# A change to a kernel

A Trainium2 kernel in raw Bass. Each change is traced through the code before it is run; then its result is given, and at the end why.

## The inputs

The reference program's inputs, by name, type and shape:

~~~text
x: float32 [12500, 32]
src: int32 [200000]
dst: int32 [200000]
edge_attr_10: float32 [200000, 10]
edge_attr_3: float32 [200000, 3]
edge_weight: float32 [200000]
L0_gnn_W1: float32 [10, 16]
L0_gnn_W2: float32 [16, 896]
L1_gnn_attn_w: float32 [64]
~~~

## The kernel

This version passes the check below. Parts that the changes do not touch are left out, as marked.

~~~python
import concourse.bass as bass
from concourse import mybir
from contextlib import ExitStack
def gnn_resnorm_kernel(nc, x, src, dst, emb, vec, weight, W1, W2, attn, out):
    f32 = mybir.dt.float32
    f32r = mybir.dt.float32r
    i32 = mybir.dt.int32
    ALU = mybir.AluOpType
    ACT = mybir.ActivationFunctionType
    AX = mybir.AxisListType
    N, DIM = x.shape
    E = src.shape[0]
    NEMB, HID = W1.shape
    P = 125
    PG = 128
    PS = 112
    EP = E // P
    NP = N // P
    assert P * EP == E and P * NP == N
    C = 40
    PAIRS = EP // (2 * C)
    GT = 4
    GW = GT * P
    GC = C // GT
    G2 = 2 * GC
    PW = 2 * GT
    PC = C // PW
    RING = 2 * PC
    NPIECES = EP // PW
    MO = 8
    NO = 6
    NOUT = NO * MO
    KF = 32
# ... lines 34 to 36 left out
    NQ = 4
# ... lines 38 to 42 left out
    NSB = E // SB
# ... lines 44 to 69 left out
    with ctx:
        def sb(name, shape, dt=f32):
            return ctx.enter_context(nc.sbuf_tensor(name, shape, dt))
        def sem(name):
            return ctx.enter_context(nc.semaphore(name))
# ... lines 75 to 79 left out
        sd_d = dram("sd_d", (E, 1))
        dir_d = dram("dir_d", (E, 3))
        keep_d = dram("keep_d", (E,))
        y0_d = dram("y0_d", (E + PAD, DIM))
        y1_d = dram("y1_d", (E + PAD, R1))
        tab_d = dram("tab_d", (N, DIM + 1))
        xp_d = dram("xp_d", (N, DIM))
        sdt_d = dram("sdt_d", (N, 1))
        sel_d = dram("sel_d", (2, 2 * PAIRS * XC, P))
# ... lines 89 to 95 stand in the diff
        startf = sb("startf", [P, NP])
        empty = sb("empty", [P, NP])
        first_i = sb("first_i", [PG, NP], i32)
        last_i = sb("last_i", [PG, NP], i32)
        head_i = sb("head_i", [P, 1], i32)
        fix_i = sb("fix_i", [P, 1], i32)
        headf = sb("headf", [P, 1])
        tailf = sb("tailf", [P, 1])
        hx_keep = sb("hx_keep", [P, DIM])
        tail1 = sb("tail1", [P, R1])
        hsd = sb("hsd", [P, 1])
        link = sb("link", [P, P])
        linkT = sb("linkT", [P, P])
        iot = sb("iot", [P, NG4])
        G_ps = [ctx.enter_context(nc.psum_tensor(f"G_ps{i}", [128, 1024], f32)) for i in range(2)]
        T_ps = [ctx.enter_context(nc.psum_tensor(f"T_ps{i}", [128, 512], f32)) for i in range(2)]
        R_ps = ctx.enter_context(nc.psum_tensor("R_ps", [128, 512], f32))
        Y_ps = ctx.enter_context(nc.psum_tensor("Y_ps", [128, 512], f32))
        src_i = sb("src_i", [PG, EP], i32)
        idx = sb("idx", [PG, RING * PW], i32)
        edge = sb("edge", [PG, RING * PW * EW])
        edge_c = edge[:, :].rearrange("p (c f) -> p c f", f=EW)
        all_sems = {}
        def S(name):
            if name not in all_sems:
                all_sems[name] = sem(name)
            return all_sems[name]
        with ExitStack() as st:
            def sbt(name, shape, dt=f32):
                return st.enter_context(nc.sbuf_tensor(name, shape, dt))
# ... lines 126 to 148 left out
            w2x = sbt("w2x", [HID, NR * MO * NQ * KF])
# ... lines 150 to 160 left out
            NSEL = 2 * PAIRS * XC
            SELB = NSEL // 4
# ... lines 163 to 165 left out
            with nc.Block() as block:
                @block.sync
                def _(sp):
# ... lines 169 to 180 left out
                    for row, k0, k1 in ((2 * KF + 8, 0, 8), (2 * KF + 24, 8, NEMB)):
                        sp.dma_start(w1x[row:row + k1 - k0, :].rearrange("k (w j) -> k w j", j=HID),
                                     W1[k0:k1, :].rearrange("k (w j) -> k w j", w=1).broadcast_to([k1 - k0, MO, HID])).then_inc(S("a_w1"), 16)
# ... lines 184 to 201 left out
                def _(pool):
# ... lines 203 to 208 left out
                    nc.gpsimd.memset(ident[:, :], 0.0).then_inc(S("a_id"), 1)
                    pool.wait_ge(S("a_id"), 1)
                    nc.gpsimd.affine_select(out=ident[:, :], in_=ident[:, :], compare_op=ALU.not_equal, fill=1.0, base=0,
                                            pattern=[[-1, 128]], channel_multiplier=1).then_inc(S("a_id"), 1)
                    nc.gpsimd.iota(node_i[:, :], [[1, NP]], base=0, channel_multiplier=NP).then_inc(S("a_iota"), 1)
                    nc.gpsimd.iota(part_i[:, :], [[0, 1]], base=0, channel_multiplier=1).then_inc(S("a_iota"), 1)
                    nc.gpsimd.iota(iot_i[:, :], [[128, NG4]], base=0, channel_multiplier=1).then_inc(S("a_iota"), 1)
                    nc.gpsimd.memset(red[:, :], 0.0).then_inc(S("a_red"), 1)
                    pool.wait_ge(S("a_red"), 1)
# ... lines 218 to 224 stand in the diff
                        nc.gpsimd.affine_select(out=blk, in_=blk, compare_op=ALU.is_ge, fill=0.0, base=0,
                                                pattern=[[-HID, MO]], channel_multiplier=1).then_inc(S("a_red"), 1)
                        pool.wait_ge(S("a_red"), 3 * i + 3)
                        nc.gpsimd.affine_select(out=blk, in_=blk, compare_op=ALU.is_ge, fill=0.0, base=HID - 1,
                                                pattern=[[HID, MO]], channel_multiplier=-1).then_inc(S("a_red"), 1)
                    pool.wait_ge(S("a_tab"), 32)
                    pool.wait_ge(S("a_head"), 1)
                    nc.gpsimd.indirect_dma_start(out=hx_keep[:, :], out_offset=None, in_=xp_d,
                                                 in_offset=bass.IndirectOffsetOnAxis(head_i[:, :], 0)).then_inc(S("a_hx"), 16)
                    pool.wait_ge(S("a_src"), 32)
                    def early(i):
                        for c in range(i * PW, (i + 1) * PW):
# ... lines 237 to 266 left out
                def _(dve):
# ... lines 268 to 278 left out
                    V.tensor_tensor(blkbuf[0:P, 0:NSB].rearrange("p (j q) -> p j q", q=P),
                                    ident[0:P, 0:P].rearrange("p (j q) -> p j q", j=1).broadcast_to([P, SPP, P]),
# ... lines 281 to 285 left out
                    step(V.tensor_scalar(diag[:, :], ident[0:P, 0:P], headf[:, :], None, ALU.mult))
# ... lines 287 to 314 left out
                    V.tensor_scalar(link[:, :], R_ps[0:P, 0:P], tailf[:, :], None, ALU.is_equal).then_inc(S("a_link0"), 2)
# ... lines 316 to 336 left out
                    w2v = w2s[:, :].rearrange("j (i d u w) -> j i w d u", i=7, d=2, w=MO)
                    w2o = w2x[:, :].rearrange("j (i w q d k u) -> j i w q d k u", i=NR, w=MO, q=NQ, d=2, k=2)
                    wrv = wr[:, :].rearrange("j (w d u) -> j w d u", w=MO, d=2)
# ... lines 340 to 358 left out
                    V.tensor_copy(linkT[:, :], Y_ps[0:P, 0:P])
# ... lines 360 to 380 left out
                def _(act):
# ... lines 382 to 397 left out
                    for a in range(2):
                        act.wait_ge(S("a_selp"), a + 1)
                        nc.scalar.activation(selT[a][:, :], T_ps[a][0:SELB, 0:4 * P], ACT.Copy).then_inc(S("a_selt"), 1)
                @block.tensor
                def _(pe):
# ... lines 403 to 405 left out
                    for a in range(2):
                        last = nc.tensor.matmul(G_ps[0][0:P, a * 512:a * 512 + NSB // 2], ones[0:P, 0:P], blkbuf[0:P, a * NSB // 2:(a + 1) * NSB // 2], start=True, stop=True)
                    last.then_inc(S("a_hrow"), 1)
                    pe.wait_ge(S("a_diag"), 2)
                    nc.tensor.matmul(R_ps[0:P, 0:P], ones[0:P, 0:P], diag[:, :], start=True, stop=True).then_inc(S("a_hrow"), 1)
                    pe.wait_ge(S("a_w2x"), 9)
                    for o in range(NR * MO):
                        last = nc.tensor.transpose(G_ps[0][:, o * HID:(o + 1) * HID], w2x[:, o * 128:(o + 1) * 128], ident[0:HID, 0:HID])
                    last.then_inc(S("a_wt"), 1)
                    pe.wait_ge(S("a_link"), 1)
                    nc.tensor.transpose(Y_ps[0:P, 0:P], link[:, :], ident[0:P, 0:P]).then_inc(S("a_linkT"), 1)
                    pe.wait_ge(S("a_sel"), 2)
                    for a in range(2):
                        for b in range(4):
                            last = nc.tensor.transpose(T_ps[a][0:SELB, b * P:(b + 1) * P], (psel, ksel)[a][:, b * SELB:(b + 1) * SELB], ident[0:P, 0:P])
                        last.then_inc(S("a_selp"), 1)
        with ExitStack() as st:
            def sbt(name, shape, dt=f32):
                return st.enter_context(nc.sbuf_tensor(name, shape, dt))
            def two(name, w, dt=f32):
                return [sbt(f"{name}_{h}", [P, w], dt) for h in range(2)]
            C1 = C + 1
            HW = NQ * KF
            xv = two("xv", C * DIM)
            xt = sbt("xt", [P, DIM * C1])
            ds = two("ds", DIM * C1)
            em = two("em", C * NEMB)
            dr = two("dr", C * 3)
            kp = two("kp", 8 * C1)
            drp = two("drp", C * 3)
            kpp = two("kpp", 8 * C1)
            nmp = two("nmp", C)
            tmp = sbt("tmp", [P, PW * 2 * 24])
# ... lines 439 to 446 stand in the diff
            th = sbt("th", [P, PW * 16])
            pa = sbt("pa", [P, PW * 24])
            pb = sbt("pb", [P, PW * 24])
            pg = sbt("pg", [P, PW * MO])
            NPC = DIM // 8
            NG = EP // GT
            NCH = 2 * PAIRS
            def slot(s):
                return edge_c[0:P, s * PW:(s + 1) * PW, :]
# ... lines 456 to 461 left out
            pav = pa[:, :].rearrange("p (c w a) -> p c w a", w=MO, a=3)
            pbv = pb[:, :].rearrange("p (c w a) -> p c w a", w=MO, a=3)
            pgv = pg[:, :].rearrange("p (c w) -> p c w", w=MO)
            cols = lambda a: a[:, :].rearrange("p (f c) -> p c f", c=C1)
            def some(n):
                return not isinstance(n, int) or n > 0
            def later(n):
                return not isinstance(n, int) or n > 1
            with nc.Block() as block:
                @block.sync
                def _(sp):
# ... lines 473 to 475 left out
                    def load(ch, h):
                        if later(ch):
                            hold(S("b_al"), ch * PC - PC)
                            hold(S("b_em"), ch * 2 - 2)
                            hold(S("b_sp"), ch * NPC - NPC)
                            hold(S("b_fs"), ch * NPC - NPC)
                        by_rows(sp, xv[h][:, :], xd_d.rearrange("(p c) f -> p (c f)", c=EP)[:, bass.ds(ch * C * DIM, C * DIM)], S(f"b_ld{h}"))
                        by_rows(sp, em[h][:, :], emb.rearrange("(p c) f -> p (c f)", c=EP)[:, bass.ds(ch * C * NEMB, C * NEMB)], S(f"b_ld{h}"))
                        by_rows(sp, dr[h][:, :], dir_d.rearrange("(p c) f -> p (c f)", c=EP)[:, bass.ds(ch * C * 3, C * 3)], S(f"b_ld{h}"))
                        by_rows(sp, kp[h][:, :].rearrange("p (a c) -> p a c", c=C1)[:, :, 1:],
                                edges(keep_d, 1)[:, bass.ds(ch * C, C)].rearrange("p (a c) -> p a c", a=1).broadcast_to([P, 8, C]), S(f"b_ld{h}"))
                    def load_post(ch, h, t):
                        if later(ch):
                            hold(S(f"b_z{h}"), t * NPC)
# ... lines 490 to 493 left out
                    def store(ch):
                        hold(S("b_zr"), ch * NPC + NPC)
                        by_rows(sp, y0_d[0:E, :].rearrange("(p c) f -> p (c f)", c=EP)[:, bass.ds(ch * C * DIM, C * DIM)], zr[:, :], S("b_st"))
                    def turn(t, first=False, last=False):
                        for h in range(2):
                            ch = t * 2 + h
                            if not last:
                                load(ch + 2, h)
                            if not (first and h == 0) and not (last and h == 1):
                                load_post(ch + 1, 1 - h, t + h)
                            if not (first and h == 0):
# ... lines 505 to 508 left out
                    turn(0, first=True)
                    with sp.Fori(1, PAIRS - 1) as t:
                        turn(t)
                    turn(PAIRS - 1, last=True)
# ... lines 513 to 515 left out
                def _(pool):
# ... lines 517 to 519 left out
                    def pace(p, c):
                        if c == 0:
                            hold(S("b_hi"), p * 3 + 3)
                        if c == 2 and (not isinstance(p, int) or p > 2):
                            hold(S("b_gs"), p * 2 - 4)
                        if c == 5 and some(p):
                            hold(S("b_mul"), p * 6 - 4)
                    def turn(t):
                        fixed = isinstance(t, int)
                        for s in range(RING):
                            p = t * RING + s
                            for c in range(PW):
                                pace(p, c)
                                i = s * PW + c
                                if c == 0 and not fixed:
                                    nc.gpsimd.tensor_copy(idx[:, i:i + PW], src_i[:, bass.ds((p + RING) * PW, PW)]).then_inc(S("b_ix"), 1)
                                    hold(S("b_ix"), p - RING + 1)
                                col = src_i[:, (p + RING) * PW + c:(p + RING) * PW + c + 1] if fixed else idx[:, i:i + 1]
                                nc.gpsimd.indirect_dma_start(out=edge_c[:, i, 8:8 + DIM], out_offset=None, in_=xp_d,
                                                             in_offset=bass.IndirectOffsetOnAxis(col, 0)).then_inc(S(f"b_gx{s}"), 16)
                    for i in range(EARLY * PW, RING * PW):
                        nc.gpsimd.indirect_dma_start(out=edge_c[:, i, 8:8 + DIM], out_offset=None, in_=xp_d,
                                                     in_offset=bass.IndirectOffsetOnAxis(src_i[:, i:i + 1], 0)).then_inc(S(f"b_gx{i // PW}"), 16)
                    turn(0)
                    with pool.Fori(1, PAIRS - 1) as t:
                        turn(t)
                @block.scalar
                def _(act):
# ... lines 548 to 556 stand in the diff
                        if later(ch):
                            act.wait_ge(S("b_hi"), ch * PC * 3 - PC * 3)
                        ev = em[h][:, :].rearrange("p (c f) -> p c f", f=NEMB)
                        A.activation(half(h)[:, :, 40:48], ev[:, :, 0:8], ACT.Copy).then_inc(S("b_em"), 1)
# ... lines 561 to 579 stand in the diff
                    def out_of_T(n, k):
                        act.wait_ge(S("b_T"), n + 1)
                        if later(n):
                            act.wait_ge(S("b_G"), n * 2 - 2)
# ... lines 584 to 610 stand in the diff
                                if gc in (3, 4):
                                    place_dst(2 * gc - 6, ch + 1, 1 - h)
                                    place_dst(2 * gc - 5, ch + 1, 1 - h)
# ... lines 614 to 628 stand in the diff
                    for i in range(NPC):
                        spread(i, 0, 0, 0)
                    place_emb(0, 0, 0)
                    for i in range(NPC):
                        place_dst(i, 0, 0)
                    for p in range(2):
                        high(p, p, 0)
                    for i in range(NPC):
                        spread(i, 1, 1, 0)
                    out_of_T(0, 0)
                    relu(0, 0)
                    out_of_T(1, 1)
                    turn(0, first=True)
# ... lines 642 to 648 stand in the diff
                @block.tensor
                def _(pe):
                    Tn = nc.tensor
                    def transposes(n, g, p):
                        if g % 2 == 0:
                            pe.wait_ge(S("b_hi"), p * 3 + 3)
# ... lines 655 to 661 stand in the diff
                        rows = slice(q * KF, (q + 1) * KF)
                        return Tn.matmul(G_ps[pair][:, a * 512:a * 512 + GW], wst[rows, r * 128:(r + 1) * 128], FT[k][rows, :], start=True, stop=True)
                    def round1(n, k):
                        pe.wait_ge(S("b_FT"), n + 1)
                        if some(n):
                            pe.wait_ge(S("b_mul"), n * 3)
                        product(k, 0, 0, 0, 0)
                        product(k, 0, 1, 0, 1)
                        product(k, 0, 2, 1, 1)
                        product(k, 0, 3, 1, 0).then_inc(S("b_G"), 1)
                    def round2(n, k):
                        pe.wait_ge(S("b_mul"), n * 3 + 1)
                        product(k, 1, 0, 0, 0)
                        product(k, 1, 1, 0, 1).then_inc(S("b_G"), 1)
                    def hidden(n, k):
                        pe.wait_ge(S("b_FT"), n + 1)
# ... lines 678 to 715 stand in the diff
                    turn(0, first=True)
# ... lines 717 to 725 stand in the diff
                    def carry_x(ch, h):
                        dve.wait_ge(S("b_fs"), ch * NPC)
                        V.tensor_copy(cols(xt)[:, 0, :], cols(ds[1 - h])[:, C, :]).then_inc(S("b_cx"), 1)
                    def fill(i, ch, h):
                        dve.wait_ge(S("b_sp"), ch * NPC + i + 1)
                        if i == 0:
                            dve.wait_ge(S("b_cx"), ch + 1)
                            if later(ch):
                                dve.wait_ge(S("b_dc"), ch * NPC - NPC)
                        part = slice(i * 8 * C1, (i + 1) * 8 * C1)
                        V.tensor_tensor_scan(out=ds[h][:, part], data0=kp[h][:, :], data1=xt[:, part],
# ... lines 737 to 746 stand in the diff
                            ev = slot(s)[:, :, d * SD + 16:d * SD + 40].rearrange("p c (a u) -> p c a u", a=3)
                            last = V.tensor_tensor(tmp[:, :].rearrange("p (c d a u) -> p c d a u", d=2, a=3, u=8)[:, :, d], ev, nv, ALU.mult)
                        last.then_inc(S("b_tv"), 1)
                    def along(p, s):
# ... lines 751 to 766 stand in the diff
                        nrm = nmp[h][:, c0:c0 + PW].rearrange("p (c w) -> p c w", w=1).broadcast_to([P, PW, MO])
                        ov = cols(O[h])[:, 1 + c0:1 + c0 + PW, :]
                        if i == 0:
                            if q == 0:
                                dve.wait_ge(S(f"b_lp{h}"), t * 96 + 96)
                            dve.wait_ge(S("b_th"), m + 1)
# ... lines 773 to 785 stand in the diff
                                            pgv.rearrange("p c (w a) -> p c w a", a=1).broadcast_to([P, PW, MO, 3]), ALU.mult).then_inc(S("b_o"), 1)
                    def carry_sums(ch, h, t):
                        if not isinstance(t, int) or t + h > 0:
                            dve.wait_ge(S(f"b_z{1 - h}"), (t + h) * NPC)
                        V.tensor_copy(cols(O[h])[:, 0, :], cols(Z[1 - h])[:, C, :]).then_inc(S("b_cs"), 1)
                    def sums(i, ch, h):
                        if i == 0:
                            dve.wait_ge(S("b_cs"), ch + 1)
                            dve.wait_ge(S("b_o"), ch * PC + PC)
                            if later(ch):
                                dve.wait_ge(S("b_zr"), ch * NPC - NPC)
                        part = slice(i * 8 * C1, (i + 1) * 8 * C1)
                        V.tensor_tensor_scan(out=Z[h][:, part], data0=kpp[h][:, :], data1=O[h][:, part],
                                             initial=0.0, op0=ALU.mult, op1=ALU.add).then_inc(S(f"b_z{h}"), 1)
                    def turn(t, first=False, last=False):
# ... lines 801 to 825 stand in the diff
                                if scan:
# ... lines 827 to 834 stand in the diff
                        V.memset(kp[h][:, :].rearrange("p (a c) -> p a c", c=C1)[:, :, 0:1], 0.0).then_inc(S("b_init"), 1)
                        V.memset(kpp[h][:, :].rearrange("p (a c) -> p a c", c=C1)[:, :, 0:1], 0.0).then_inc(S("b_init"), 1)
                    V.memset(Z[1][:, :], 0.0).then_inc(S("b_init"), 1)
                    V.tensor_copy(cols(xt)[:, 0, :], hx_keep[:, :]).then_inc(S("b_cx"), 1)
                    V.memset(tmp[:, 0:1], 0.0).then_inc(S("b_init"), 1)
# ... lines 840 to 855 stand in the diff
                    dve.wait_ge(S("b_z1"), PAIRS * NPC)
                    V.tensor_copy(hx_keep[:, :], cols(Z[1])[:, C, :]).then_inc(S("b_tail"), 1)
                    dve.wait_ge(S("b_tail"), 1)
        NPIECE = 4
        KP = NP // NPIECE
        assert KP * NPIECE == NP
        def piece_of(ap, i, width):
            return ap[0:P, i * KP * width:(i + 1) * KP * width].rearrange("p (k f) -> p k f", f=width)
# ... lines 864 to 879 left out
        far = both.enter_context(nc.sbuf_tensor("far", [KL, FU * KL], f32r))
        assert NG4 * KL == NP and KP == KL and NPIECE == NG4
        with ExitStack() as st:
            def sbt(name, shape, dt=f32):
                return st.enter_context(nc.sbuf_tensor(name, shape, dt))
# ... lines 885 to 894 left out
            with nc.Block() as block:
                @block.tensor
                def _(pe):
                    nc.tensor.matmul(R_ps[0:P, 0:DIM], link[:, :], hx_keep[:, :], start=True, stop=True).then_inc(S("c_carry"), 1)
                @block.gpsimd
                def _(pool):
# ... lines 901 to 921 left out
                def _(dve):
# ... lines 923 to 931 left out
                    step(V.tensor_scalar(far[:, :].rearrange("p (f k) -> p f k", k=KL),
                                         ident[0:KL, 0:KL].rearrange("p (f k) -> p f k", f=1).broadcast_to([KL, FU, KL]), -1.0, FAR, ALU.add, ALU.mult))
# ... lines 934 to 938 left out
                    V.tensor_tensor(fixr[:, :], R_ps[0:P, 0:DIM], fixr[:, :], ALU.add).then_inc(S("fix"), 1)
# ... lines 940 to 955 left out
                def _(act):
                    for i in range(NPIECE):
# ... lines 958 to 960 left out
                        nc.scalar.activation(by_feature(tb[0], i), by_node(i), ACT.Copy).then_inc(S("c_hi"), 1)
                @block.sync
                def _(sp):
# ... lines 964 to 969 left out
        with ExitStack() as st:
            def sbt(name, shape, dt=f32):
                return st.enter_context(nc.sbuf_tensor(name, shape, dt))
            def two(name, w, dt=f32):
                return [sbt(f"{name}_{h}", [P, w], dt) for h in range(2)]
# ... lines 975 to 982 left out
            SLOTS = [(G_ps[0][:, 0:512], G_ps[0][:, 512:1024]), (G_ps[1][:, 0:512], G_ps[1][:, 512:1024]),
                     (T_ps[0][:, :], T_ps[1][:, :]), (R_ps[:, :], Y_ps[:, :])]
# ... lines 985 to 998 left out
            Z = two("Zb", T1 * C1)
# ... lines 1000 to 1002 left out
            with nc.Block() as block:
                @block.sync
                def _(sp):
# ... lines 1006 to 1030 left out
                    with sp.Fori(0, PAIRS - 1) as t:
# ... lines 1032 to 1035 left out
                    for h in range(2):
                        store(2 * PAIRS - 2 + h, h, PAIRS - 1)
                    for h in range(2):
                        sp.wait_ge(S(f"d_st{h}"), 32 * PAIRS)
                @block.gpsimd
                def _(pool):
                    for h in range(2):
                        nc.gpsimd.memset(idx[h][:, :], 0).then_inc(S("d_idxz"), 1)
                    def fetch(t, first=False):
                        for h in range(2):
                            pool.wait_ge(S(f"d_idx{h}"), t * 32 + 32)
                            pool.sem_inc(S("go"), 1)
                            if not (first and h == 0):
# ... lines 1049 to 1056 left out
                    fetch(0, first=True)
                    with pool.Fori(1, PAIRS) as t:
                        fetch(t)
                @block.scalar
                def _(act):
                    def chunk(h, t):
# ... lines 1063 to 1068 left out
                        nc.scalar.activation(zo[:, :, DIM + 1], mx[h][:, 1:C1], ACT.Copy).then_inc(S(f"d_zr{h}"), 1)
                        act.wait_ge(S(f"d_z{h}"), t + 1)
                        nc.scalar.activation(zo[:, :, 0:T1], Zv[h][:, 1:], ACT.Copy).then_inc(S(f"d_zr{h}"), 1)
                    with act.Fori(0, PAIRS) as t:
# ... lines 1073 to 1075 left out
                def _(pe):
                    def column(ch, h, j):
# ... lines 1078 to 1087 left out
                        for (f0, f1, w), ps in zip(FUS, slot):
                            last = nc.tensor.matmul(ps[0:PE2, 0:w], hotk[h][:, j * P:j * P + PE2], far[:, 0:w], start=False, stop=True)
                        last.then_inc(S("d_col"), 1)
                    with pe.Fori(0, PAIRS) as t:
# ... lines 1092 to 1095 left out
                def _(dve):
# ... lines 1097 to 1111 left out
                    def chunk(h, t):
# ... lines 1113 to 1143 left out
                        for i in range(3):
                            part = slice(i * FS * C1, (i + 1) * FS * C1)
                            last = V.tensor_tensor_scan(out=Z[h][:, part], data0=dec[:, :], data1=wx[:, part], initial=0.0, op0=ALU.mult, op1=ALU.add)
                        last.then_inc(S(f"d_z{h}"), 1)
# ... lines 1148 to 1162 left out
                    with dve.Fori(0, PAIRS - 1) as t:
# ... lines 1164 to 1168 left out
                    chunk(0, PAIRS - 1)
                    for j in range(XC):
                        pick(2 * PAIRS - 1, 1, j)
                    chunk(1, PAIRS - 1)
# ... lines 1173 to 1176 left out
        with ExitStack() as st:
            def sbt(name, shape, dt=f32):
                return st.enter_context(nc.sbuf_tensor(name, shape, dt))
# ... lines 1180 to 1188 left out
            with nc.Block() as block:
                @block.tensor
                def _(pe):
                    pe.wait_ge(S("e_dm"), 1)
                    nc.tensor.matmul(R_ps[0:P, 0:P], ones[0:P, 0:P], dm[:, :], start=True, stop=True).then_inc(S("e_mrow"), 1)
                    pe.wait_ge(S("e_dm"), 2)
                    nc.tensor.matmul(Y_ps[0:P, 0:P], ones[0:P, 0:P], dm[:, :], start=True, stop=True).then_inc(S("e_mrow"), 1)
# ... lines 1196 to 1198 left out
                def _(pool):
# ... lines 1200 to 1209 left out
                def _(dve):
# ... lines 1211 to 1217 left out
                    V.tensor_scalar(dm[:, :], ident[0:P, 0:P], mt, None, ALU.mult).then_inc(S("e_dm"), 1)
                    step(V.tensor_scalar(am[:, :], linkT[:, :], -1.0, BIG, ALU.add, ALU.mult))
                    dve.wait_ge(S("e_mrow"), 1)
                    step(V.tensor_tensor(cw[:, :], R_ps[0:P, 0:P], linkT[:, :], ALU.mult))
# ... lines 1222 to 1225 left out
                    V.tensor_scalar(dm[:, :], ident[0:P, 0:P], sm[:, 1:2], None, ALU.mult).then_inc(S("e_dm"), 1)
                    dve.wait_ge(S("e_mrow"), 2)
                    step(V.tensor_scalar(am[:, :], Y_ps[0:P, 0:P], mt, 0.0, ALU.subtract, ALU.max))
# ... lines 1229 to 1245 left out
                def _(act):
# ... lines 1247 to 1253 left out
                def _(sp):
# ... lines 1255 to 1276 left out
~~~

## The check

Each version is built for the chip and then run in the instruction-level simulator with its race detector on. The run must end, and the outputs must be finite and agree with the reference within bounds. A version can fail by a data race, a semaphore race, a deadlock, NaN or inf, wrong values, a read of memory that it has not written, or a refusal by the build. The simulator fills memory that was never written with NaN and refuses most reads of bytes that still belong to an earlier tile.

## Change 1, to the kernel above

~~~diff
--- before.py
+++ after.py
@@ -89,7 +89,7 @@
         ident = sb("ident", [128, 128])
         ones = sb("ones", [128, 128])
         wst = sb("wst", [128, NR * 128])
-        red = sb("red", [128, 2 * 32])
+        red = sb("red", [128, 3 * 32])
         attn_b = sb("attn_b", [P, 2 * DIM])
         xn = sb("xn", [P, NP * DIM])
         endf = sb("endf", [P, NP])
@@ -218,7 +218,7 @@
                     nc.gpsimd.memset(w1x[:, :], 0.0).then_inc(S("a_wh0"), 1)
                     nc.gpsimd.memset(xp[:, :], 0.0).then_inc(S("a_xp0"), 1)
                     nc.gpsimd.memset(edge_c[:, :, SD + 40:EW], 0.0)
-                    for i in range(2):
+                    for i in range(3):
                         blk = red[:, i * KF + i * MO:i * KF + (i + 1) * MO]
                         nc.gpsimd.memset(blk, 1.0).then_inc(S("a_red"), 1)
                         pool.wait_ge(S("a_red"), 3 * i + 2)
@@ -439,8 +439,9 @@
             HL = [sbt(f"HL{h}", [P, PW * HW]) for h in range(2)]
             FT = [sbt(f"FT{k}", [128, GW]) for k in range(2)]
             hid = [sbt(f"hid{k}", [128, GW]) for k in range(2)]
-            prod = [[sbt(f"prod{k}_{i}", [128, 2 * GW]) for i in range(3)] for k in range(2)]
-            rt = [sbt(f"rt{k}", [96, GW]) for k in range(2)]
+            prod = [[sbt(f"prod{k}_{i}", [128, 2 * GW]) for i in range(3)] for k in range(4)]
+            rt = sbt("rt", [128, GW])
+            YW = 2 * KF
             O = two("O", C1 * DIM)
             Z = two("Z", C1 * DIM)
             zr = sbt("zr", [P, C * DIM])
@@ -548,9 +549,10 @@
                     A = nc.scalar
                     HSCALE = (2.0 / NEMB) ** 0.5
                     def spread(i, ch, h, t):
-                        act.wait_ge(S(f"b_ld{h}"), t * 128 + 128)
-                        if some(ch):
-                            act.wait_ge(S("b_fs"), ch * NPC)
+                        if i == 0:
+                            act.wait_ge(S(f"b_ld{h}"), t * 128 + 128)
+                            if some(ch):
+                                act.wait_ge(S("b_fs"), ch * NPC)
                         A.activation(cols(xt)[:, 1:, i * 8:(i + 1) * 8], xv[h][:, :].rearrange("p (c f) -> p c f", f=DIM)[:, :, i * 8:(i + 1) * 8], ACT.Copy).then_inc(S("b_sp"), 1)
                     def place_emb(ch, h, t):
                         act.wait_ge(S(f"b_ld{h}"), t * 128 + 128)
@@ -561,19 +563,16 @@
                         A.activation(half(h)[:, :, SD + 40:SD + 32 + NEMB], ev[:, :, 8:NEMB], ACT.Copy).then_inc(S("b_em"), 1)
                     def place_dst(i, ch, h):
                         act.wait_ge(S("b_fs"), ch * NPC + i + 1)
-                        if later(ch):
-                            act.wait_ge(S("b_hi"), ch * PC * 3 - PC * 3)
                         A.activation(half(h)[:, :, SD + 8 + i * 8:SD + 16 + i * 8], cols(ds[h])[:, 1:, i * 8:(i + 1) * 8], ACT.Copy).then_inc(S("b_dc"), 1)
                     def gather_sums(i, ch, h, t):
                         act.wait_ge(S(f"b_z{h}"), t * NPC + i + 1)
-                        if some(ch):
+                        if i == 0 and some(ch):
                             act.wait_ge(S("b_st"), ch * 32)
                         A.activation(zr[:, :].rearrange("p (c f) -> p c f", f=DIM)[:, :, i * 8:(i + 1) * 8], cols(Z[h])[:, 1:, i * 8:(i + 1) * 8], ACT.Copy).then_inc(S("b_zr"), 1)
                     def high(p, s, ch):
                         act.wait_ge(S("b_al"), p + 1)
-                        act.wait_ge(S("b_em"), ch * 2 + 2)
-                        if later(p):
-                            act.wait_ge(S("b_T"), p * 2 - 2)
+                        if s % PC == 0:
+                            act.wait_ge(S("b_em"), ch * 2 + 2)
                         for d in range(2):
                             A.activation(HLv[s % 2][:, :, 0:3, d], tiles(s)[:, :, :, d], ACT.Copy).then_inc(S("b_hi"), 1)
                         A.activation(HLv[s % 2][:, :, 3], tiles(s)[:, :, 0], ACT.Copy).then_inc(S("b_hi"), 1)
@@ -584,27 +583,25 @@
                         A.activation(FT[k][:, :], T_ps[0][:, 0:GW], ACT.Copy).then_inc(S("b_FT"), 1)
                     def relu(n, k):
                         act.wait_ge(S("b_H"), n + 1)
-                        if later(n):
-                            act.wait_ge(S("b_mul"), n * 3 - 3)
                         A.activation(hid[k][:, :], T_ps[1][:, 0:GW], ACT.Relu, scale=HSCALE).then_inc(S("b_hid"), 1)
-                    def out_of_R(n, k):
-                        act.wait_ge(S("b_R"), n + 1)
-                        if later(n):
-                            act.wait_ge(S("b_Y"), n - 1)
-                        A.activation(rt[k][:, :], R_ps[0:96, 0:GW], ACT.Copy).then_inc(S("b_rt"), 1)
+                    def out_of_R(m):
+                        act.wait_ge(S("b_R"), m + 1)
+                        A.activation(rt[:, :], R_ps[:, 0:GW], ACT.Copy).then_inc(S("b_rt"), 1)
                     def tanh(m):
-                        act.wait_ge(S("b_Y"), m * 2 + 2)
-                        if some(m):
-                            act.wait_ge(S("b_gs"), m * 2)
+                        act.wait_ge(S("b_Y"), m + 1)
                         A.activation(th[:, :].rearrange("p (c f) -> p c f", f=16),
-                                     Y_ps[0:P, 0:PW * NOUT].rearrange("p (c f) -> p c f", f=NOUT)[:, :, 0:16], ACT.Tanh).then_inc(S("b_th"), 1)
+                                     Y_ps[0:P, :].rearrange("p (c f) -> p c f", f=YW)[:, :, 0:16], ACT.Tanh).then_inc(S("b_th"), 1)
                     def turn(t, first=False, last=False):
                         for g in range(G2):
                             n, k, gc, h = t * G2 + g, g % 2, g % GC, g // GC
                             ch = t * 2 + h
-                            if k == 1 and not (last and g + 3 >= G2):
-                                s = (g + 3) // 2
+                            if k == 0 and not (first and g < 4):
+                                tanh(t * RING + g // 2 - 2)
+                            if k == 0 and not (last and g + 4 >= G2):
+                                s = (g + 4) // 2
                                 high(t * RING + s, s % RING, t * 2 + s // PC)
+                            if k == 1 and not (first and g < 2):
+                                out_of_R(t * RING + g // 2 - 1)
                             if not (last and h == 1):
                                 if gc == 0:
                                     place_emb(ch + 1, 1 - h, t + h)
@@ -614,15 +611,11 @@
                             if not last and gc in (6, 7):
                                 spread(2 * gc - 12, ch + 2, h, t + 1)
                                 spread(2 * gc - 11, ch + 2, h, t + 1)
-                            if not (first and h == 0) and gc in (6, 8):
+                            if not (first and h == 0) and gc in (7, 9):
+                                gather_sums(gc - 7, ch - 1, 1 - h, t - 1 + h)
                                 gather_sums(gc - 6, ch - 1, 1 - h, t - 1 + h)
-                                gather_sums(gc - 5, ch - 1, 1 - h, t - 1 + h)
-                            if not (first and g == 0):
-                                out_of_R(n - 1, 1 - k)
                             if not (last and g == G2 - 1):
                                 relu(n + 1, 1 - k)
-                            if k == 1 and not (first and g < 3):
-                                tanh(t * RING + (g - 3) // 2)
                             if not (last and g >= G2 - 2):
                                 out_of_T(n + 2, k)
                     act.wait_ge(S("b_init"), 6)
@@ -642,7 +635,8 @@
                     with act.Fori(1, PAIRS - 1) as t:
                         turn(t)
                     turn(PAIRS - 1, last=True)
-                    out_of_R(NG - 1, 1)
+                    tanh(NPIECES - 2)
+                    out_of_R(NPIECES - 1)
                     tanh(NPIECES - 1)
                     for i in range(NPC):
                         gather_sums(i, NCH - 1, 1, PAIRS - 1)
@@ -655,7 +649,7 @@
                         if some(n):
                             pe.wait_ge(S("b_FT"), n)
                         for c in range(GT):
-                            col0 = (g % 2 * GT + c) * HW
+                            col0 = (c * 2 + g % 2) * HW
                             last = Tn.transpose(T_ps[0][:, c * P:(c + 1) * P], HL[g // 2 % 2][:, col0:col0 + HW], ident[0:P, 0:P])
                         last.then_inc(S("b_T"), 1)
                     def product(k, r, q, pair, a):
@@ -678,38 +672,43 @@
                         if some(n):
                             pe.wait_ge(S("b_hid"), n)
                         Tn.matmul(T_ps[1][:, 0:GW], wst[2 * KF:3 * KF, 128:256], FT[k][2 * KF:3 * KF, :], start=True, stop=True).then_inc(S("b_H"), 1)
-                    def reduce(n, k):
-                        pe.wait_ge(S("b_mul"), n * 3 + 3)
-                        if some(n):
-                            pe.wait_ge(S("b_rt"), n)
-                        for a in range(2):
-                            for o in range(3):
-                                i = (o, (0, 2, 1)[o])[a]
-                                last = Tn.matmul(R_ps[32 * o:32 * o + 32, 0:GW], red[:, a * KF:(a + 1) * KF], prod[k][i][:, a * GW:(a + 1) * GW], start=(a == 0), stop=(a == 1))
-                        last.then_inc(S("b_R"), 1)
-                    def back(n, k):
-                        pe.wait_ge(S("b_rt"), n + 1)
-                        if k == 0 and some(n):
-                            pe.wait_ge(S("b_yr"), n)
+                    def sum_round(m, b, u):
+                        if u == 0:
+                            pe.wait_ge(S("b_mul"), m * 6 + 6)
+                            if some(m):
+                                pe.wait_ge(S("b_rt"), m)
+                        for q in range(4):
+                            pair, a = ((0, 0), (1, 0), (2, 0), (0, 1), (2, 1), (1, 1))[q % 2 * 3 + u]
+                            last = Tn.matmul(R_ps[32 * q:32 * q + 32, 0:GW], red[:, u * KF:(u + 1) * KF],
+                                             prod[b * 2 + q // 2][pair][:, a * GW:(a + 1) * GW], start=(u == 0), stop=(u == 2))
+                        if u == 2:
+                            last.then_inc(S("b_R"), 1)
+                    def back(m):
+                        pe.wait_ge(S("b_rt"), m + 1)
+                        if some(m):
+                            pe.wait_ge(S("b_yr"), m * 2)
                         pe.sem_inc(S("go"), 1)
                         for c in range(GT):
-                            last = Tn.transpose(Y_ps[0:P, (k * GT + c) * NOUT:(k * GT + c) * NOUT + 96], rt[k][:, c * P:(c + 1) * P],
-                                                ident[0:96, 0:96].rearrange("p (i a f) -> p a i f", a=4, f=MO))
+                            last = Tn.transpose(Y_ps[0:P, c * 128:(c + 1) * 128], rt[:, c * P:(c + 1) * P], ident[:, :])
                         last.then_inc(S("b_Y"), 1)
                     def turn(t, first=False, last=False):
                         for g in range(G2):
                             n, k = t * G2 + g, g % 2
                             g2, p2 = (g + 2) % G2, t * RING + (g + 2) // 2
+                            m, b = t * RING + g // 2 - 1, (g // 2 - 1) % 2
+                            sums_due = not (first and g < 2)
                             round1(n, k)
-                            if not (first and g == 0):
-                                reduce(n - 1, 1 - k)
+                            if sums_due:
+                                sum_round(m, b, 2 * k)
+                            if not (last and g >= G2 - 2):
+                                transposes(n + 2, g2, p2)
                             round2(n, k)
                             if not (last and g == G2 - 1):
                                 hidden(n + 1, 1 - k)
-                            if not (first and g < 2):
-                                back(n - 2, k)
-                            if not (last and g >= G2 - 2):
-                                transposes(n + 2, g2, p2)
+                            if sums_due and k == 0:
+                                sum_round(m, b, 1)
+                            if sums_due and k == 1:
+                                back(m)
                     transposes(0, 0, 0)
                     hidden(0, 0)
                     transposes(1, 1, 0)
@@ -717,9 +716,9 @@
                     with pe.Fori(1, PAIRS - 1) as t:
                         turn(t)
                     turn(PAIRS - 1, last=True)
-                    reduce(NG - 1, 1)
-                    back(NG - 2, 0)
-                    back(NG - 1, 1)
+                    for u in range(3):
+                        sum_round(NPIECES - 1, 1, u)
+                    back(NPIECES - 1)
                 @block.vector
                 def _(dve):
                     V = nc.vector
@@ -737,10 +736,9 @@
                                              initial=0.0, op0=ALU.mult, op1=ALU.add).then_inc(S("b_fs"), 1)
                     def turned(p, s, ch, h, t):
                         dve.wait_ge(S(f"b_gx{s}"), t * 16 * PW + 16 * PW)
-                        dve.wait_ge(S("b_dc"), ch * NPC + NPC)
-                        dve.wait_ge(S(f"b_ld{h}"), t * 128 + 128)
-                        if some(p):
-                            dve.wait_ge(S("b_al"), p)
+                        if s % PC == 0:
+                            dve.wait_ge(S("b_dc"), ch * NPC + NPC)
+                            dve.wait_ge(S(f"b_ld{h}"), t * 128 + 128)
                         c0 = s % PC * PW
                         nv = dr[h][:, c0 * 3:(c0 + PW) * 3].rearrange("p (c a u) -> p c a u", a=3, u=1).broadcast_to([P, PW, 3, 8])
                         for d in range(2):
@@ -751,16 +749,15 @@
                         dve.wait_ge(S("b_tv"), p + 1)
                         V.tensor_reduce(slot(s).rearrange("p c (d f) -> p (c d) f", d=2)[:, :, 0:8], tv.rearrange("p cd a u -> p cd u a"),
                                         AX.X, ALU.add).then_inc(S("b_al"), 1)
-                    def multiply(n, k, i):
+                    def multiply(n, k, b, i):
                         if i == 0:
                             dve.wait_ge(S("b_hid"), n + 1)
-                        dve.wait_ge(S("b_G"), n * 2 + (1, 1, 2)[i])
-                        if i == 0 and later(n):
-                            dve.wait_ge(S("b_R"), n - 1)
+                        if i != 1:
+                            dve.wait_ge(S("b_G"), n * 2 + (1, 1, 2)[i])
                         gv = G_ps[(0, 1, 0)[i]][:, :].rearrange("p (a e) -> p a e", a=2)[:, :, 0:GW]
-                        V.tensor_tensor(prod[k][i][:, :].rearrange("p (a e) -> p a e", a=2), gv,
+                        V.tensor_tensor(prod[b][i][:, :].rearrange("p (a e) -> p a e", a=2), gv,
                                         hid[k][:, :].rearrange("p (a e) -> p a e", a=1).broadcast_to([128, 2, GW]), ALU.mult).then_inc(S("b_mul"), 1)
-                    yv = Y_ps[0:P, 0:PW * NOUT].rearrange("p (c f) -> p c f", f=NOUT)
+                    yv = Y_ps[0:P, :].rearrange("p (c f) -> p c f", f=YW)
                     thv = th[:, :].rearrange("p (c f) -> p c f", f=16)
                     def post(i, m, h, q, t):
                         c0 = q * PW
@@ -773,13 +770,11 @@
                             V.tensor_tensor(pav, yv[:, :, 16:24].rearrange("p c (w a) -> p c w a", a=1).broadcast_to([P, PW, MO, 3]),
                                             drp[h][:, c0 * 3:(c0 + PW) * 3].rearrange("p (c w a) -> p c w a", w=1, a=3).broadcast_to([P, PW, MO, 3]),
                                             ALU.mult).then_inc(S("b_pa"), 1)
-                            if some(m):
-                                dve.wait_ge(S("b_o"), m)
                             V.scalar_tensor_tensor(pgv, thv[:, :, 8:16], TG, nrm, ALU.mult, ALU.mult).then_inc(S("b_gs"), 1)
                             V.scalar_tensor_tensor(ov[:, :, 0:8], thv[:, :, 0:8], TG, nrm, ALU.mult, ALU.mult).then_inc(S("b_gs"), 1)
                         if i == 1:
                             dve.wait_ge(S("b_pa"), m + 1)
-                            V.tensor_tensor(pbv, pav, yv[:, :, 24:48].rearrange("p c (a w) -> p c w a", a=3), ALU.add).then_inc(S("b_yr"), 2)
+                            V.tensor_tensor(pbv, pav, yv[:, :, KF:KF + 24].rearrange("p c (a w) -> p c w a", a=3), ALU.add).then_inc(S("b_yr"), 2)
                         if i == 2:
                             dve.wait_ge(S("b_yr"), m * 2 + 2)
                             V.tensor_tensor(ov[:, :, 8:32].rearrange("p c (w a) -> p c w a", a=3), pbv,
@@ -801,25 +796,26 @@
                         for g in range(G2):
                             n, k, gc, h = t * G2 + g, g % 2, g % GC, g // GC
                             ch = t * 2 + h
+                            b = g % 4
                             scan = None
                             if gc < 4 and not (last and h == 1):
                                 scan = lambda: fill(gc, ch + 1, 1 - h)
-                            if 4 <= gc < 8 and not (first and h == 0):
-                                scan = lambda: sums(gc - 4, ch - 1, 1 - h)
-                            multiply(n, k, 0)
-                            multiply(n, k, 1)
-                            if k == 0 and not (first and g < 4):
-                                q = (g - 4) // 2
+                            if 5 <= gc < 9 and not (first and h == 0):
+                                scan = lambda: sums(gc - 5, ch - 1, 1 - h)
+                            multiply(n, k, b, 0)
+                            multiply(n, k, b, 1)
+                            if k == 1 and not (first and g < 5):
+                                q = (g - 5) // 2
                                 post(2, t * RING + q, q % RING // PC, q % RING % PC, t if q >= 0 else t - 1)
                             if gc == 0 and not (last and h == 1):
                                 carry_x(ch + 1, 1 - h)
-                            if gc == 3 and not (first and h == 0):
+                            if gc == 4 and not (first and h == 0):
                                 carry_sums(ch - 1, 1 - h, t - 1 + h)
-                            if k == 1 and scan:
+                            if k == 0 and scan:
                                 scan()
-                            multiply(n, k, 2)
-                            if k == 0:
-                                q = (g + 4) // 2
+                            multiply(n, k, b, 2)
+                            if k == 1:
+                                q = (g + 5) // 2
                                 more = not (last and q >= RING)
                                 if more:
                                     turned(t * RING + q, q % RING, t * 2 + q // PC, q % RING // PC, t + q // RING)
@@ -827,8 +823,8 @@
                                     scan()
                                 if more:
                                     along(t * RING + q, q % RING)
-                            elif not (first and g < 3):
-                                q = (g - 3) // 2
+                            elif not (first and g < 4):
+                                q = (g - 4) // 2
                                 for i in range(2):
                                     post(i, t * RING + q, q % RING // PC, q % RING % PC, t if q >= 0 else t - 1)
                     for h in range(2):
@@ -840,16 +836,17 @@
                     dve.wait_ge(S("b_init"), 6)
                     for i in range(NPC):
                         fill(i, 0, 0)
-                    for p in range(2):
+                    for p in range(3):
                         turned(p, p, 0, 0, 0)
                         along(p, p)
                     turn(0, first=True)
                     with dve.Fori(1, PAIRS - 1) as t:
                         turn(t)
                     turn(PAIRS - 1, last=True)
-                    post(2, NPIECES - 2, 1, PC - 2, PAIRS - 1)
-                    for i in range(3):
-                        post(i, NPIECES - 1, 1, PC - 1, PAIRS - 1)
+                    post(2, NPIECES - 3, 1, PC - 3, PAIRS - 1)
+                    for p in range(2):
+                        for i in range(3):
+                            post(i, NPIECES - 2 + p, 1, PC - 2 + p, PAIRS - 1)
                     carry_sums(NCH - 1, 1, PAIRS - 1)
                     for i in range(NPC):
                         sums(i, NCH - 1, 1)
~~~

### Trace

1. Hunks in order.
 - `red` grows to 96 columns, with three blocks and `a_red` reaching 10.
 - `prod` has four sets and `rt` is one [128, GW] tile. `YW` = 64 is the new pitch in `Y_ps`.
 - ACT: waits leave `spread`, `place_dst`, `gather_sums`, `high`, `relu`, `out_of_R` and `tanh`, and the turn is reordered.
 - PE: `transposes` takes alternate edges. `reduce` becomes `sum_round` per piece in `R_ps`, and `back` runs per piece into `Y_ps`.
 - DVE: waits leave `turned`, `multiply` and `post`, the schedule shifts by one group, the prologue has three pieces and the epilogue is new.

2. `red`. Block i is at 32i+8i: columns 0-7, 40-47, 80-87. The waits are 3i+2 and 3i+3 and the last increment gives 3i+4, so i=2 waits for 8 and 9 after 7. Slice u of 32 columns puts the sum in rows 8u..8u+7 and zeros elsewhere.

3. Are the outputs in their new places correct? Row 32q+8u+w of `R_ps` is transposed to column c*128+32q+8u+w of `Y_ps`. At pitch 64 that is edge 2c+q//2, feature (q%2)*32+8u+w. `col0 = (c * 2 + g % 2) * HW` gives even groups edges 0,2,4,6, and `prod[b * 2 + q // 2]` takes the even group for q<2. The old order was (0,a0),(1,a0),(2,a0),(0,a1),(2,a1),(1,a1). The new tuple is the same, read at 0:24 and 32:56. It agrees. The transpose takes [128,125] with a full 128x128 `ident`, and 4*128 columns fill one bank.

4. PSUM accumulation. Four groups are open in `R_ps`, one per 32-partition quadrant. The Trainium skill's PSUM page makes the zero region bank × quadrant, so each u=0 start clears only its own quadrant. The order u=0 (k=0), u=1 (end of k=0), u=2 (k=1) is start, middle, stop. All 128 rows are written before `rt` copies them.

5. `R_ps` and `rt`. For m=0, `sum_round` waits `b_mul` 6 in group 2, and `out_of_R(0)` waits `b_R` 1. For m=1, u=0 waits `b_rt` 1. Can `out_of_R(1)` overwrite `rt` before `back(0)` reads it? ACT in piece 2 runs `tanh(0)`, waiting `b_Y` 1, before `out_of_R(1)`. Closed. At the end the order is `tanh(N-2)`, `out_of_R(N-1)`, `tanh(N-1)`, so the same holds.

6. `Y_ps` and `th`. `back(m)` waits `b_yr` 2m, raised by `post(1, m-1)`, which follows the two `b_gs` operations and the `b_th` wait. So `tanh(m)`, through `b_Y` m+1, follows the readers of `th`, VectorE being a strict FIFO.

7. `prod`. `b = g % 4` and G2 = 20, so sets continue across turns. `multiply(n)` waits `b_hid` and `b_G` 2n+1 from `round1(n)`, issued after the `sum_round` u=2 of piece m-2; matmuls complete in order. i=1 needs the same 2n+1 that i=0 awaited.

8. `hid`, `HL`, `FT`. `relu(n+1)` waits `b_H` n+2; PE reached that hidden after `round1(n)` waited `b_mul` 3n. `high(j+2)` follows `out_of_T(2j+1)`, which waited `b_T` 2j+2, covering both readers of that `HL`. At group 0 `out_of_T(1, 1)` waited 2. `transposes(n+2)` waits `b_FT` n+2, given in ACT group n-1, so moving it before `round2` makes no cycle.

9. Other thinned waits. `place_dst` loses `b_hi`, but `place_emb` of the same chunk still waits 15ch at gc 0. `turned` now waits for `b_dc` and `b_ld` at s%5==0 only, and both are monotone over the chunk. `spread` and `gather_sums` wait at i==0, ahead of later calls on the same queue.

10. Cycles. `along(j+3)` ends piece j and `high(j+2)` runs in it, so data is ready. `tanh(0)` at group 4 needs `back(0)` at PE group 3, which needs `out_of_R(0)` at ACT group 3, fed by `sum_round` in PE group 3 ahead of `back`. Piece 5: `fill(3)` in DVE group 3, `place_dst` in ACT group 4, `turned(5)` in DVE group 5. `sums` at gc 5-8 feed `gather_sums` 0,1 at gc 7 and 2,3 at gc 9. No cycle is seen.

11. DVE epilogue. In the last turn g=18 gives `post(0/1)` q=7 and g=19 gives `post(2)` q=7, that is NPIECES-3. The epilogue then calls `post(2, NPIECES - 3, ...)` again. Does it harm? `pbv` and `pgv` still hold that piece and the output is the same slice of `O[1]`, so the values repeat. `b_o` is one too high: N after `post(2, N-2)`. The final `sums` waits `b_o` N, which is then met before `post(2, N-1)`. It first waits `b_cs` NCH, raised by `carry_sums`, issued after `post(2, N-1)` on the same strict FIFO. The order survives.

12. Same-engine overwrites. In steady state `turned(p)` writes `tmp` long after `along(p-1)`, with a round trip through `b_mul` and `b_G` between. In the prologue `turned(1)` directly follows `along(0)`, which reads `tmp`, and nothing waits on `b_al`. The epilogue rewrites `pgv` after `post(2, N-2)` reads it with only the `pav` operation between, since the `b_o` wait is gone. Both are write-after-read on VectorE. The Trainium skill's VectorE page warns of read-after-write and says a next op that is not held can start earlier. It measures no write overtaking an older read; streams enter one pipe in order, so the read comes first. Whether the detector asks for a semaphore here is not shown. This stays a risk.

13. Space. Six new `prod` tiles are 24000 B, less 2000 B for `rt`, plus 128 B. The printed tiles of that scope come to about 135 KB and `edge` to 30 KB; the rest depends on left-out sizes, so no total forms, but nothing points above 208 KB.

14. Weighing. Layout, accumulation and cross-engine orders close. The repeated `post` is harmless through `b_cs`. The riskiest access is the unguarded `tmp` rewrite in the prologue, closed only by VectorE's in-order queue. The forecast is a pass, with a data race report as the main alternative.

Verdict before the run: it passes the check (chance of passing: 70 in 100).

### Result

The version failed with a data race.

~~~text
RaceCondition: Single-core race (core 0)
WRITE(tmp) without proper synchronization with prior op READ(tmp) which is DVE instruction #229, but this WRITE is only synchronized with DVE instructions through #228.
Prior Instruction I-5858 : DVE TensorReduce wait:S[b_tv]>=1 out=[dt.float32@edge_set:[[7680, 125], [48, 16], [1, 8]]] in=[dt.float32@tmp_set:[[384, 125], [24, 16], [1, 8], [8, 3]]] op=AluOpType.add axis=AxisListType.X  update:S[b_al]++1
Current Instruction I-5860 : DVE TensorTensor wait:S[b_gx1]>=128 out=[dt.float32@tmp_set:[[384, 125], [48, 8], [1, 24]]] in=[dt.float32@edge_set+784:[[7680, 125], [96, 8], [1, 24]], dt.float32@dr_0_set+24:[[120, 125], [1, 24], [0, 8]]] op=AluOpType.mult 
~~~

## Trying a fix

Step 12 names it: #229 is `along(0)` reading `tmp`, I-5860 is prologue `turned(1)`, and #228 the last operation `b_tv` covers. The prologue needs the removed `b_al` wait. Its epilogue twin needs `b_o`; step 11's repeated `post` lacks it and miscounts.

~~~diff
--- before.py
+++ after.py
@@ -838,4 +838,6 @@
                         fill(i, 0, 0)
                     for p in range(3):
+                        if p:
+                            dve.wait_ge(S("b_al"), p)
                         turned(p, p, 0, 0, 0)
                         along(p, p)
@@ -844,6 +846,6 @@
                         turn(t)
                     turn(PAIRS - 1, last=True)
-                    post(2, NPIECES - 3, 1, PC - 3, PAIRS - 1)
                     for p in range(2):
+                        dve.wait_ge(S("b_o"), NPIECES - 2 + p)
                         for i in range(3):
                             post(i, NPIECES - 2 + p, 1, PC - 2 + p, PAIRS - 1)
~~~

`b_al` 1 and 2 order `turned(1)` and `turned(2)` after the reads of `tmp`. In the turns, the `b_mul` to `b_G` round trip orders `tmp`, `pgv` and `pbv`. Without the repeat, `b_o` stands at NPIECES-2 and NPIECES-1 when awaited, and ends at NPIECES for `sums`, so no wait is starved. No space is added. Another thinned wait hiding a second race is the main remaining risk. Chance of passing: 85 in 100.

The patched version passed the check.

The run confirms that the patched version passes the check; it was not run on a chip. The `b_al` wait before `turned(1)` cures the reported race, and the one before `turned(2)` orders the next reuse of `tmp` in the same way. The thinned waits in the turns stay removed. What the two waits give up is free issue of `turned(1)` and `turned(2)` in the prologue. The epilogue hunk, with the `b_o` waits and the dropped repeat, was not run alone, so its need rests on the code.

## Why change 1 failed

The deciding rule comes from the message: for the check, a write after a read on VectorE needs a semaphore wait that reaches the reader or an explicit drain between the two, and queue order is not enough. Before the change, `if some(p): dve.wait_ge(S("b_al"), p)` in `turned` gave that order at every piece after the first, the prologue's included.

Harm on a chip is unclear. The Trainium skill's VectorE page reports stale data for a same-engine read after a write, which is the other order, and says that an op that is not held starts earlier.

The trace in hindsight. Step 12 found the exact pair, then leaned on "streams enter one pipe in order", and step 14 repeated that as the closing line. The removed `b_al` and `b_o` waits had DVE as both signaller and waiter and guarded just such overwrites, which should have outweighed the queue argument.

The second risk in step 12 is likely a race too, though no run shows it: `post(0, N-1)` rewrites `pgv`, and its `b_th` wait reaches back to `post(1, N-2)` but not to `post(2, N-2)`. Step 12 missed the same pair one piece earlier: `post(0, N-2)` rewrites `pgv` after the repeated `post(2, N-3)` reads it, and its `b_th` wait does not reach that read either. The patched version waits on `b_o` before each of the two epilogue pieces.

Step 11 called the repeated `post(2, NPIECES - 3, ...)` harmless. Its final `b_cs` argument stands, but the second write of the `O[1]` slice has no wait covering the first, which is likely a race, not run alone. Its extra increment would also let a restored `b_o` wait pass early. The patched version drops the call.

To carry over. When a change drops a wait whose signaller and waiter are both VectorE, find for each reuse of the scratch buffer, prologue and epilogue included, another awaited semaphore that reaches the last reader or an explicit drain between the two; a round trip that exists in the loop may be absent where the same calls run back to back.
